# A change to a kernel

A Trainium2 kernel in raw Bass. Each change is traced through the code before it is run; then its result is given, and at the end why.

## The inputs

The reference program's inputs, by name, type and shape:

~~~text
x: float32 [16, 256, 256]
ctx_1024: float32 [16, 256, 256]
mask_BxS2_bk1: bool [16, 256]
L0_attn_A: float32 [64, 64]
L0_attn_Bm: float32 [256, 64]
L0_attn_W_imp: float32 [256, 64]
L0_attn_W_router: float32 [64, 256]
L0_attn_compress: float32 [64, 256, 128]
L0_attn_K: float32 [8192, 128]
L0_attn_V: float32 [8192, 256]
L0_xattn_Wq: float32 [256, 1024]
L0_xattn_Wkv: float32 [256, 2048]
L0_xattn_Wo: float32 [1024, 256]
L0_xattn_bo: float32 [256]
L0_ffn_controller: float32 [256, 32, 4]
L0_ffn_f1: float32 [256, 32, 4, 32]
L0_ffn_bias: float32 [32, 4, 32]
L0_ffn_f2: float32 [32, 4, 32, 256]
~~~

## The kernel

This version passes the check below. Parts that the changes do not touch are left out, as marked.

~~~python
from contextlib import ExitStack
import numpy as np
import concourse.bass as bass
from concourse import mybir
F32 = mybir.dt.float32
F32R = mybir.dt.float32r
U32 = mybir.dt.uint32
U8 = mybir.dt.uint8
ALU = mybir.AluOpType
ACT = mybir.ActivationFunctionType
AX = mybir.AxisListType.X
P = 128
B, S, D = 16, 256, 256
KT = D // P
TT = S // P
SD = 64
NC = 64
R = 128
NK = 8192
TOPK = 8
STW = 1024
H, DH = 16, 64
INNER = H * DH
NP = H // 2
GT = 32
SLOTS = 128
F = 32
NG = B * S // GT
NT = B * S // P
NQ = SLOTS // 4
RAD = 16
EPS = 1e-5
K_SCALE = float(R) ** -0.5
A_SCALE = float(DH) ** -0.5
E_LO, E_HI = float(np.exp(np.float32(-5.0))), float(np.exp(np.float32(5.0)))
PRE_PE = {k: n + 1 for n, k in enumerate(("scan1", "scan2", "hproj", "imp_pe", "impT_pe", "nw_pe", "nws_pe"))}
PRE_DVE = {k: n + 1 for n, k in enumerate(("scan1_evac", "scan2_evac", "hm_evac", "imp_max", "imp_sm", "uw_done",
                                           "nw_evac", "nd_done"))}
CB = 512
CH = 2048
NCH = NK // CH
PER = CH // CB
SCORES = NK // CB
NEX = 6
def turn_jobs(c):
    cross, mid, prep, out = (0 <= c + n < B for n in (0, 1, 2, -1))
    jobs = []
    if cross:
        jobs += [("K", c, j) for j in range(4)]
    if out:
        jobs += [("WO", c - 1, t) for t in range(TT)]
    if cross:
        jobs += [("Q", c, j) for j in range(4)]
    if prep:
        jobs += [("q", c + 2, 0)]
    if cross:
        jobs += [("PV", c, p) for p in range(NP)]
    if mid:
        jobs += [("V", c + 1, j) for j in range(4)]
    return jobs
JOB = {key: n for n, key in enumerate(key for c in range(-2, B + 1) for key in turn_jobs(c))}
def build(nc, x, xT, ctxT, mcol, A, AT, BmT, WimpT, WrT, comp, KmT, V, Wq, Wk, Wv, Wo, bo, ctrl, f1, fb, f2,
          ident, tie, cidx, out):
    rsc = nc.dram_tensor("den_scratch", [4, P, S], F32, kind="Internal").ap()
    scd = nc.dram_tensor("shared_compress", [B * KT, P * R], F32, kind="Internal").ap()
    x2d = nc.dram_tensor("x2_scratch", [B * S, D], F32, kind="Internal").ap()
    with ExitStack() as ctx:
        names = {}
        def sem(name):
            if name not in names:
                names[name] = ctx.enter_context(nc.semaphore(name))
            return names[name]
        def sb(stack, name, shape, dt=F32):
            return stack.enter_context(nc.sbuf_tensor(name, shape, dt))
        def ps(name, cols):
            return ctx.enter_context(nc.psum_tensor(name, [P, cols], F32))
# ... lines 77 to 82 left out
        neghalf = sb(ctx, "neghalf", [P, 2])
# ... lines 84 to 118 left out
        xt = sb(work, "xT_in", [P, KT, S])
        sct = sb(work, "sc_in", [P, KT, R])
        qth = [sb(work, f"qT_hi{i}", [P, S], F32R) for i in range(2)]
        qtl = [sb(work, f"qT_lo{i}", [P, S], F32R) for i in range(2)]
# ... lines 123 to 134 left out
        acc = sb(work, "x_sum", [P, TT, D])
# ... lines 136 to 141 left out
        ve2 = sb(work, "ln2_var", [P, TT])
        rs2 = sb(work, "ln2_rstd", [P, TT])
# ... lines 144 to 154 left out
        U = 4
# ... lines 156 to 191 left out
        scd_v = scd.rearrange("(b k) (p r) -> b p k r", k=KT, r=R)
        xn_v = x.rearrange("(b t p) d -> b t p d", p=P, t=TT)
# ... lines 194 to 199 left out
        def wait_apart(eng, name, v):
            if not isinstance(v, int):
                if eng not in spare:
                    spare[eng] = eng.alloc_register("wait_value")
                eng.reg_mov(spare[eng], v)
                v = spare[eng]
            eng.wait_ge(sem("v_const"), 1)
            eng.wait_ge(sem(name), v)
        def need(eng, name, v):
            if v > 0:
                eng.wait_ge(sem(name), v)
        def job_bank(key):
            return pp[JOB[key] % 2]
        def job_free(eng, key):
            need(eng, f"proj_free{JOB[key] % 2}", JOB[key] // 2)
        def job_full(eng, key):
            need(eng, f"proj_full{JOB[key] % 2}", JOB[key] // 2 + 1)
        def job_done(eng, key):
            need(eng, f"proj_free{JOB[key] % 2}", JOB[key] // 2 + 1)
        def full(key):
            return sem(f"proj_full{JOB[key] % 2}")
        def free(key):
            return sem(f"proj_free{JOB[key] % 2}")
        def score_block(c, e):
            n = 2 * SCORES * c + 3 * SCORES + e
            return n, n // (2 * SCORES), n // SCORES % TT, n % SCORES
        TURNS = range(-3, B + 1)
        class Step:
            def __init__(self, turn, u):
                self.turn, self.u = turn, u
                self.whole = not isinstance(turn, int)
                self.n = turn * U + u
            def has(self, k):
                return self.whole or 0 <= self.n + k < NT
            def buf(self, k):
                return (self.u + k) % U
            def at(self, k):
                return self.n + k
            def w(self, eng, name, k, per=1):
                v = (self.n + k + 1) * per
                if not isinstance(v, int) or v > 0:
                    eng.wait_ge(sem(name), v)
            def wbuf(self, eng, name, k, per=16):
                v = (self.turn + (self.u + k) // U + 1) * per
                if not isinstance(v, int) or v > 0:
                    eng.wait_ge(sem(f"{name}{self.buf(k)}"), v)
        def steps(eng, body):
            for n in range(-U, U):
                body(Step(n // U, n % U))
            with eng.Fori(1, NT // U - 1) as i:
                for u in range(U):
                    body(Step(i, u))
            for n in range(NT - U, NT + U):
                body(Step(n // U, n % U))
# ... lines 254 to 256 left out
        def apart(eng):
            eng.wait_ge(sem("v_const"), 1)
        STAGES = [(KmT, c, kh[:, c * STW:(c + 1) * STW], kl[:, c * STW:(c + 1) * STW]) for c in range(NK // STW)]
        STAGES += [(w, k, wh[:, n, k, :], wl[:, n, k, :]) for n, w in enumerate((Wq, Wk, Wv)) for k in range(KT)]
        NCS = P * R // 512
        @block.sync
        def _(sp):
# ... lines 264 to 284 left out
            for c in TURNS:
                m, a, p = c + 1, c + 2, c - 1
                if 0 <= m < B:
                    need(sp, "ctx_lo", m)
                    sp.dma_start(ct[:, :, :], ctxT[:, :, m * S:(m + 1) * S]).then_inc(sem("ct_in"), 16)
                    need(sp, "x1_done", TT * m)
                    sp.dma_start(acc[:, 1, :], xn_v[m, 1]).then_inc(sem("xn_in1"), 16)
                if 0 <= a + 1 < B:
                    if a >= 0:
                        job_full(sp, ("q", a, 0))
                    sp.dma_start(xt[:, :, :], xT[:, :, (a + 1) * S:(a + 2) * S]).then_inc(sem("xt_in"), 16)
                    sp.dma_start(sct[:, :, :], scd_v[a + 1]).then_inc(sem("sct_in"), 16)
                if 0 <= p < B:
                    need(sp, "x2_done", p + 1)
                    sp.dma_start(x2_v[p], x1[p % 2][:, :, :]).then_inc(sem("x2_stored"), 16)
                if 0 <= a < B:
                    need(sp, "x1_done", TT * (a - 1) + 1)
                    sp.dma_start(acc[:, 0, :], xn_v[a, 0]).then_inc(sem("xn_in0"), 16)
                if 0 <= c < B:
                    for h in range(2):
                        n = 2 * c + h
                        need(sp, "rden_done", n + 1)
                        sp.dma_start(rsc[n % 4], rden).then_inc(sem("rden_stored"), 16)
                        sp.wait_ge(sem("rden_stored"), 16 * (n + 1))
                        need(sp, "sim_full", NP * c + 4 * h + 4)
                        for o in range(2):
                            for e in range(2):
                                sp.dma_start(kt[64 * o:64 * o + 64, 4 * h + e:4 * h + e + 3:2, :],
                                             rsc_v[n % 4, o, :, e, 0, :].unsqueeze(0).to_broadcast([64, 2, S]))\
                                    .then_inc(sem("rb_in"), 16)
            sp.wait_ge(sem("x2_stored"), 16 * B)
            sp.dma_start(ctr[:, :, :], ctrl).then_inc(sem("e_const"), 16)
            sp.dma_start(tiet[:, :], tie).then_inc(sem("e_const"), 16)
            sp.dma_start(fbt[:, :], fb).then_inc(sem("e_const"), 16)
            def quad_load(t):
                if t.has(3):
                    t.w(sp, "ffn2_pe", -1)
                    u = t.buf(3)
                    sp.dma_start(f1q[u][:, :, :], f1[:, :, bass.ts(t.at(3), P)]).then_inc(sem(f"fq_in{u}"), 16)
                    sp.dma_start(f2q[u][:, :], f2[t.at(3)]).then_inc(sem(f"fq_in{u}"), 16)
            def tile_load(t):
                if t.has(3):
                    t.w(sp, "xbT_pe", -1)
                    t.w(sp, "x2_hi", -1)
                    t.w(sp, "x2_lo", -1)
                    u = t.buf(3)
                    sp.dma_start(xb[u][:, :], x2_t[t.at(3)]).then_inc(sem(f"xb_in{u}"), 16)
            def tile_again(t):
                if t.has(3):
                    t.w(sp, "sum3", -1)
                    u = t.buf(3)
                    sp.dma_start(xc[u][:, :], x2_t[t.at(3)]).then_inc(sem(f"xc_in{u}"), 16)
# ... lines 337 to 341 left out
        def _(pe):
            def mm(o, l, r, start=True, stop=True):
                return nc.tensor.matmul(o, l, r, start=start, stop=stop, skip_group_check=True)
            def mm3(o, lh, ll, rh, rl, first, last):
                mm(o, lh, rh, start=first, stop=False)
                mm(o, lh, rl, start=False, stop=False)
                return mm(o, ll, rh, start=False, stop=last)
# ... lines 349 to 419 left out
            def score(c, e):
                n, batch, tile, r = score_block(c, e)
                if not 0 <= batch < B:
                    return
                if e % SCORES == 0:
                    job_done(pe, ("q", batch, 0))
                need(pe, "score_evac", n - 2)
                kc, tc = slice(r * CB, (r + 1) * CB), slice(tile * P, (tile + 1) * P)
                hi, lo = qth[batch % 2][:, tc], qtl[batch % 2][:, tc]
                mm3(scb[n % 3], hi, lo, kh[:, kc], kl[:, kc], True, True).then_inc(sem("score_full"), 1)
            def project(key, weight, cols, rh, rl):
                job_free(pe, key)
                for o in range(2):
                    cs = slice(cols + o * P, cols + (o + 1) * P)
                    for k in range(KT):
                        last = mm3(job_bank(key)[:, o * S:(o + 1) * S], wh[:, weight, k, cs], wl[:, weight, k, cs],
                                   rh[:, k, :], rl[:, k, :], k == 0, k == KT - 1)
                last.then_inc(full(key), 1)
            def x1_transpose(batch, tile):
                need(pe, "x1_done", TT * batch + tile + 1)
                if tile == 0:
                    need(pe, "exp_done", H * batch)
                else:
                    need(pe, "exp_done", H * batch - 1)
                for k in range(KT):
                    last = nc.tensor.transpose(sp_[tile][:, k * P:(k + 1) * P],
                                               x1[batch % 2][:, tile, k * P:(k + 1) * P], idn[:, :])
                last.then_inc(sem("x1T_pe"), 1)
            def sims(c, p):
                if p == 0:
                    for j in range(4):
                        job_done(pe, ("K", c, j))
                        job_done(pe, ("Q", c, j))
                need(pe, "exp_done", H * c + 2 * p)
                for k in range(KT):
                    for o in range(2):
                        r = slice(64 * o, 64 * o + 64)
                        last = mm(sp_[o][:, k * S:(k + 1) * S], kt[r, p, k * P:(k + 1) * P], qt[r, p, :])
                last.then_inc(sem("sim_full"), 1)
# ... lines 459 to 479 left out
                    last.then_inc(sem("den_full"), 1)
            for c in TURNS:
                m, a, p = c + 1, c + 2, c - 1
                cross, mid, prep, out = (0 <= b < B for b in (c, m, a, p))
                if cross:
                    need(pe, "ctx_lo", c + 1)
                for j in range(4):
                    if cross:
                        project(("K", c, j), 1, 2 * j * P, cth, ctl)
                    score(c, j)
                if cross:
                    x1_transpose(c, 1)
                for tile in range(TT):
                    if out:
                        key = ("WO", p, tile)
# ... lines 495 to 506 left out
                        project(("Q", c, j), 0, 2 * j * P, x1h, x1l)
                    score(c, 8 + j)
                if prep:
                    key = ("q", a, 0)
                    need(pe, "xt_in", 16 * (a + 1))
                    need(pe, "sct_in", 16 * (a + 1))
                    job_free(pe, key)
                    for k in range(KT):
                        last = mm(job_bank(key)[:, 0:S], sct[:, k, :], xt[:, k, :], k == 0, k == KT - 1)
# ... lines 516 to 536 left out
                    score(c, 28 + j)
                if mid:
                    x1_transpose(m, 0)
            def select(t):
                if t.has(2):
                    u = t.buf(2)
                    t.wbuf(pe, "xb_in", 2)
                    t.w(pe, "bd_done", -2)
                    for k in range(KT):
                        last = nc.tensor.transpose(e_small[u][:, k * P:(k + 1) * P], xb[u][:, k * P:(k + 1) * P],
                                                   idn[:, :])
                    last.then_inc(sem("xbT_pe"), 1)
                if t.has(1):
                    u = t.buf(1)
                    t.w(pe, "xbT_evac", 1)
                    for k in range(KT):
                        last = mm(e_small[u][:, 256:384], ctr[:, k, :], xbt[u][:, k, :], start=(k == 0),
                                  stop=(k == KT - 1))
                    last.then_inc(sem("logit_pe"), 1)
                if t.has(0):
                    u = t.buf(0)
                    t.w(pe, "perm_done", 0)
                    nc.tensor.transpose(e_small[u][:, 384:512], pm[u][:, :, :].rearrange("p g t -> p (g t)"),
                                        idn[:, :]).then_inc(sem("perm_pe"), 1)
                if t.has(-1):
                    u = t.buf(-1)
                    t.w(pe, "bd_done", -1)
                    t.w(pe, "x2_lo", -1)
                    t.w(pe, "disp_act", -3)
                    t.w(pe, "disp_dve", -3)
                    rhs = bd[u][:, :, :].rearrange("p g s -> p (g s)")
                    for k in range(KT):
                        mm(e_disp[2 * (u % 2) + k], xbh[u][:, k * P:(k + 1) * P], rhs, True, False)
                        last = mm(e_disp[2 * (u % 2) + k], xbl[u][:, k * P:(k + 1) * P], rhs, False, True)
                    last.then_inc(sem("disp_pe"), 1)
# ... lines 572 to 627 left out
        def _(act):
# ... lines 629 to 658 left out
            def weights8(batch, tile):
                need(act, "idx_done", TT * batch + tile + 1)
                nc.scalar.activation(w8[:, tile, :], v8[:, tile, :], ACT.Exp, bias=nb[:, tile:tile + 1], scale=K_SCALE,
                                     accum_out=wsum[:, tile, 0:1]).then_inc(sem("w8_exp"), 1)
            def score_out(c, e):
                n, batch, tile, r = score_block(c, e)
                if not 0 <= batch < B:
                    return
                need(act, "score_full", n + 1)
                if n % PER == 0:
                    need(act, "cand_done", n // PER - 1)
                i = n % PER
                nc.scalar.copy(srow[n // PER % 2][:, i * CB:(i + 1) * CB], scb[n % 3]).then_inc(sem("score_evac"), 1)
            def x1_hi(batch, tile):
                need(act, "x1T_pe", TT * batch + tile + 1)
                nc.scalar.copy(x1h[:, :, tile * P:(tile + 1) * P],
                               sp_[tile][:, 0:D].rearrange("p (k s) -> p k s", k=KT)).then_inc(sem("x1_hi"), 1)
            def heads_out(key, to):
                job_full(act, key)
                nc.scalar.copy(to, job_bank(key)[:, :]).then_inc(free(key), 1)
            for c in TURNS:
                m, a, p = c + 1, c + 2, c - 1
                cross, mid, prep, out = (0 <= b < B for b in (c, m, a, p))
                for j in range(4):
                    if cross:
                        need(act, "ot_done", 2 * (c - 1) + 1 + j // 2)
                        heads_out(("K", c, j), kt[:, 2 * j:2 * j + 2, :].rearrange("p a s -> p (a s)"))
                    score_out(c, j)
                if mid:
                    weights8(m, 0)
                if cross:
                    x1_hi(c, 1)
                for e in range(4, 8):
                    score_out(c, e)
                for j in range(4):
                    if cross:
                        heads_out(("Q", c, j), qt[:, 2 * j:2 * j + 2, :].rearrange("p a s -> p (a s)"))
                    score_out(c, 8 + j)
                if prep:
                    job_full(act, ("q", a, 0))
                    nc.scalar.copy(qth[a % 2][:, :], job_bank(("q", a, 0))[:, 0:S]).then_inc(sem("q_hi"), 1)
                for n in range(NP):
                    if cross:
                        need(act, "sim_full", NP * c + n + 1)
                        for o in range(2):
                            i = H * c + 2 * n + o
                            need(act, "den_full", (i - NEX) // 4 + 1)
                            nc.scalar.activation(ex[i % NEX][:, :, :].rearrange("p k s -> p (k s)"), sp_[o][:, :],
                                                 ACT.Exp, scale=A_SCALE).then_inc(sem("exp_done"), 1)
                    score_out(c, 12 + 2 * n)
                    score_out(c, 13 + 2 * n)
                    if cross and n:
                        key = ("PV", c, n - 1)
                        job_full(act, key)
                        nc.scalar.copy(qt[:, n - 1, :], job_bank(key)[:, 0:S]).then_inc(free(key), 1)
                    if mid and n == 1:
                        need(act, "ct_in", 16 * (m + 1))
                        nc.scalar.copy(cth[:, :, :], ct[:, :, :]).then_inc(sem("ctx_hi"), 1)
                    if mid and n == 5:
                        weights8(m, 1)
                if cross:
                    key = ("PV", c, NP - 1)
                    job_full(act, key)
                    nc.scalar.copy(qt[:, NP - 1, :], job_bank(key)[:, 0:S]).then_inc(free(key), 1)
                for j in range(4):
                    if mid:
                        heads_out(("V", m, j), vv[:, j // 2, 512 * (j % 2):512 * (j % 2) + 512])
                    score_out(c, 28 + j)
                if mid:
                    x1_hi(m, 0)
            def select(t):
                if t.has(2):
                    u = t.buf(2)
                    t.w(act, "xbT_pe", 2)
                    t.w(act, "logit_pe", -2)
                    nc.scalar.copy(xbt[u][:, :, :].rearrange("p k s -> p (k s)"), e_small[u][:, 0:256])\
                        .then_inc(sem("xbT_evac"), 1)
                    t.w(act, "disp_pe", -2)
                    t.w(act, "x2_lo", -2)
                    nc.scalar.copy(xbh[u][:, :], xb[u][:, :]).then_inc(sem("x2_hi"), 1)
                if t.has(0):
                    u = t.buf(0)
                    t.w(act, "perm_pe", 0)
                    t.w(act, "disp_pe", -4)
                    for g in range(4):
                        r = slice(GT * g, GT * (g + 1))
                        last = nc.scalar.copy(bd[u][r, g, :], e_small[u][r, 384:512])
                    last.then_inc(sem("bd_done"), 1)
                if t.has(-1):
                    apart(act)
                    t.w(act, "disp_pe", -1)
                    dst = dtt[:, 0, :, bass.ts(t.at(-1), 4)].rearrange("p s g -> p g s")
                    nc.scalar.copy(dst, e_disp[2 * (t.buf(-1) % 2)].rearrange("p (g s) -> p g s", g=4))\
                        .then_inc(sem("disp_act"), 1)
# ... lines 753 to 800 left out
        def _(dve):
            def after(name, ins, n):
                ins.then_inc(sem(name), 1)
                dve.wait_ge(sem(name), n)
# ... lines 805 to 877 left out
            def own(ins):
                n_own[0] += 1
                ins.then_inc(sem("own"), 1)
                dve.wait_ge(sem("own"), n_own[0])
            def candidates(c, s):
                g = NCH * TT * c + 3 * NCH + s
                batch, tile, i = g // (NCH * TT), g // NCH % TT, g % NCH
                if not 0 <= batch < B:
                    return
                cs = slice(8 * i, 8 * i + 8)
                need(dve, "score_evac", PER * (g + 1))
                own(nc.vector.max(cv[:, tile, cs], srow[g % 2][:, :]))
                nc.vector.max_index(ci[:, tile, cs], cv[:, tile, cs], srow[g % 2][:, :]).then_inc(sem("cand_done"), 1)
            def merge(batch, tile):
                need(dve, "cand_done", NCH * (TT * batch + tile + 1))
                need(dve, "rden_stored", 32 * (batch - 1))
                own(nc.vector.max(v8[:, tile, :], cv[:, tile, :]))
                nc.vector.tensor_scalar(nb[:, tile:tile + 1], v8[:, tile, 0:1], -K_SCALE, None, ALU.mult)
                own(nc.vector.max_index(p8[:, :], v8[:, tile, :], cv[:, tile, :]))
                nc.vector.tensor_tensor(cf[:, :], ci[:, tile, :], cix[:, 0, :], ALU.add)
                own(nc.vector.tensor_tensor(eq[:, :, :], cix[:, 1, :].unsqueeze(1).to_broadcast([P, TOPK, NCH * 8]),
                                            p8[:, :].unsqueeze(2).to_broadcast([P, TOPK, NCH * 8]), ALU.is_equal))
                own(nc.vector.tensor_tensor(eq[:, :, :], eq[:, :, :],
                                            cf[:, :].unsqueeze(1).to_broadcast([P, TOPK, NCH * 8]), ALU.mult))
                with nc.allow_low_precision(reason="one index below 2^24 and zeros: exact"):
                    nc.vector.tensor_reduce(i8[:, tile, :], eq[:, :, :], AX, ALU.add).then_inc(sem("idx_done"), 1)
            def value_sum(batch, tile, ks):
                if ks[0] == 0:
                    need(dve, "w8_exp", TT * batch + tile + 1)
                    own(nc.vector.reciprocal(wsum[:, tile, 1:2], wsum[:, tile, 0:1]))
                    own(nc.vector.tensor_scalar(w8[:, tile, :], w8[:, tile, :], wsum[:, tile, 1:2], None, ALU.mult))
                    need(dve, f"xn_in{tile}", 16 * (batch + 1))
                    need(dve, "vg_in", 16 * TOPK * (TT * batch + tile + 1))
                for k in ks:
                    own(nc.vector.scalar_tensor_tensor(acc[:, tile, :], vg[:, k, :], w8[:, tile, k:k + 1],
                                                       acc[:, tile, :], ALU.mult, ALU.add))
                if ks[-1] == TOPK - 1:
                    own(nc.vector.bn_stats(st[:, tile, :], acc[:, tile, :]))
                    own(nc.vector.bn_aggr(ag[:, tile, :], st[:, tile, :]))
                    nc.vector.tensor_scalar(ve[:, tile:tile + 1], ag[:, tile, 1:2], EPS, None, ALU.add)\
                        .then_inc(sem("sum_done"), 1)
            def value_norm(batch, tile):
                need(dve, "rstd1", TT * batch + tile + 1)
                need(dve, "x2_stored", 16 * (batch - 1))
                nc.vector.tensor_scalar(x1[batch % 2][:, tile, :], acc[:, tile, :], ag[:, tile, 0:1],
                                        rs[:, tile:tile + 1], ALU.subtract, ALU.mult).then_inc(sem("x1_done"), 1)
            def x1_lo(batch, tile):
                need(dve, "x1_hi", TT * batch + tile + 1)
                ts = slice(tile * P, (tile + 1) * P)
                nc.vector.tensor_tensor(x1l[:, :, ts], sp_[tile][:, 0:D].rearrange("p (k s) -> p k s", k=KT),
                                        x1h[:, :, ts].bitcast(F32), ALU.subtract).then_inc(sem("x1_lo"), 1)
            def den_inverse(c, h):
                n = 2 * c + h
                need(dve, "den_full", 2 * n + 2)
                need(dve, "rden_stored", 16 * n)
                need(dve, "idx_done", TT * min(c + 1, B - 1) + 2)
                nc.vector.reciprocal(rden, den).then_inc(sem("rden_done"), 1)
            for c in TURNS:
                m, a, p = c + 1, c + 2, c - 1
                cross, mid, prep, out = (0 <= b < B for b in (c, m, a, p))
                if cross:
                    x1_lo(c, 1)
                candidates(c, 0)
                if mid:
                    value_sum(m, 0, range(0, 4))
                if out:
                    z = x1[p % 2]
                    need(dve, "bo_done", p + 1)
                    for tile in range(TT):
                        key = ("WO", p, tile)
                        job_full(dve, key)
                        nc.vector.tensor_tensor(z[:, tile, :], job_bank(key)[:, 0:D], z[:, tile, :], ALU.add)\
                            .then_inc(free(key), 1)
                    for tile in range(TT):
                        job_done(dve, ("WO", p, tile))
                        own(nc.vector.bn_stats(st2[:, tile, :], z[:, tile, :]))
                        own(nc.vector.bn_aggr(ag2[:, tile, :], st2[:, tile, :]))
                    nc.vector.tensor_scalar(ve2[:, :], ag2[:, :, 1], EPS, None, ALU.add).then_inc(sem("sum2_done"), 1)
                candidates(c, 1)
                if mid:
                    value_sum(m, 0, range(4, TOPK))
                candidates(c, 2)
                if prep:
                    key = ("q", a, 0)
                    need(dve, "q_hi", a + 1)
                    nc.vector.tensor_tensor(qtl[a % 2][:, :], job_bank(key)[:, 0:S], qth[a % 2][:, :].bitcast(F32),
                                            ALU.subtract).then_inc(free(key), 1)
                candidates(c, 3)
                if mid:
                    merge(m, 1)
                if out:
                    need(dve, "rstd2", p + 1)
                    for tile in range(TT):
                        last = nc.vector.tensor_scalar(z[:, tile, :], z[:, tile, :], ag2[:, tile, 0:1],
                                                       rs2[:, tile:tile + 1], ALU.subtract, ALU.mult)
                    last.then_inc(sem("x2_done"), 1)
                candidates(c, 4)
                if mid:
                    value_norm(m, 0)
                candidates(c, 5)
                if cross:
                    den_inverse(c, 0)
                candidates(c, 6)
                if mid:
                    value_sum(m, 1, range(TOPK))
                if cross:
                    den_inverse(c, 1)
                candidates(c, 7)
                if mid:
                    value_norm(m, 1)
                if prep:
                    merge(a, 0)
                if mid:
                    x1_lo(m, 0)
            def select(t):
                if t.has(1):
                    u = t.buf(1)
                    t.w(dve, "logit_pe", 1)
                    t.w(dve, "perm_kept", -3)
                    src = e_small[u][:, 256:384].rearrange("p (g t) -> p g t", t=GT)
                    nc.vector.tensor_tensor(lg[u][:, :, :], src, tiet[:, :].unsqueeze(1).to_broadcast([P, 4, GT]),
                                            ALU.add).then_inc(sem("logits"), 1)
                    t.w(dve, "logits", 1)
                    nc.vector.tensor_reduce(mx[u][:, :], lg[u][:, :, :], AX, ALU.max).then_inc(sem("logit_max"), 1)
                    t.w(dve, "logit_max", 1)
                    t.w(dve, "perm_pe", -3)
                    nc.vector.tensor_tensor(pm[u][:, :, :], lg[u][:, :, :],
                                            mx[u][:, :].unsqueeze(2).to_broadcast([P, 4, GT]), ALU.is_equal)\
                        .then_inc(sem("perm_done"), 1)
                    apart(dve)
                    t.w(dve, "perm_done", 1)
                    nc.vector.tensor_copy(pma[:, bass.ts(t.at(1), P)], pm[u][:, :, :].rearrange("p g t -> p (g t)"))\
                        .then_inc(sem("perm_kept"), 1)
                if t.has(-1):
                    apart(dve)
                    t.w(dve, "disp_pe", -1)
                    dst = dtt[:, 1, :, bass.ts(t.at(-1), 4)].rearrange("p s g -> p g s")
                    nc.vector.tensor_copy(dst, e_disp[2 * (t.buf(-1) % 2) + 1].rearrange("p (g s) -> p g s", g=4))\
                        .then_inc(sem("disp_dve"), 1)
# ... lines 1017 to 1085 left out
        def _(pool):
            for n, (src, c, hi, lo) in enumerate(STAGES):
                pool.wait_ge(sem("stage_hi"), n + 1)
                nc.gpsimd.tensor_tensor(lo, stg[n % 2][:, :], hi.bitcast(F32), ALU.subtract)\
                    .then_inc(sem("stage_split"), 1)
            pool.wait_ge(sem("main_ready"), 1)
            def gather(batch, tile, ks):
                if ks[0] == 0:
                    need(pool, "sum_done", TT * batch + tile)
                    need(pool, "idx_done", TT * batch + tile + 1)
                for k in ks:
                    pool.indirect_dma_start(out=vg[:, k, :], out_offset=None, in_=V_rows,
                                            in_offset=bass.IndirectOffsetOnAxis(ap=i8[:, tile, k:k + 1], axis=0))\
                        .then_inc(sem("vg_in"), 16)
            def rstd1(batch, tile):
                need(pool, "sum_done", TT * batch + tile + 1)
                nc.gpsimd.tensor_tensor(rs[:, tile:tile + 1], ve[:, tile:tile + 1], neghalf[:, 0:1], ALU.pow)\
                    .then_inc(sem("rstd1"), 1)
            for c in TURNS:
                m, a, p = c + 1, c + 2, c - 1
                cross, mid, prep, out = (0 <= b < B for b in (c, m, a, p))
                if mid:
                    gather(m, 0, range(TOPK))
                if cross:
                    need(pool, "x1T_pe", TT * (c + 1))
                    for tile in range(TT):
                        last = nc.gpsimd.tensor_tensor(x1[c % 2][:, tile, :], x1[c % 2][:, tile, :], bob[:, :], ALU.add)
                    last.then_inc(sem("bo_done"), 1)
                if mid:
                    rstd1(m, 0)
                for h in range(H):
                    if cross:
                        i = H * c + h
                        need(pool, "exp_done", i + 1)
                        for k in range(KT):
                            last = nc.gpsimd.tensor_scalar(ex[i % NEX][:, k, :], ex[i % NEX][:, k, :], ub[:, k, c:c + 1],
                                                           E_LO, ALU.min, ALU.max)
                        last.then_inc(sem("clip_done"), 1)
                    if out and h == 3:
                        need(pool, "sum2_done", p + 1)
                        nc.gpsimd.tensor_tensor(rs2[:, :], ve2[:, :], neghalf[:, :], ALU.pow).then_inc(sem("rstd2"), 1)
                    if mid and h == 5:
                        need(pool, "ctx_hi", m + 1)
                        nc.gpsimd.tensor_tensor(ctl[:, :, :], ct[:, :, :], cth[:, :, :].bitcast(F32), ALU.subtract)\
                            .then_inc(sem("ctx_lo"), 1)
                    if mid and h >= 8:
                        gather(m, 1, (h - 8,))
                if mid:
                    rstd1(m, 1)
                for half in range(2):
                    if cross:
                        need(pool, "rb_in", 64 * (2 * c + half + 1))
                        for n in (4 * half + 2, 4 * half + 3):
                            job_done(pool, ("PV", c, n))
                        hs = slice(4 * half, 4 * half + 4)
                        nc.gpsimd.tensor_tensor(qt[:, hs, :], qt[:, hs, :], kt[:, hs, :], ALU.mult)\
                            .then_inc(sem("ot_done"), 1)
            def select(t):
                if t.has(2):
                    u = t.buf(2)
                    t.w(pool, "x2_hi", 2)
                    t.w(pool, "disp_pe", -2)
                    nc.gpsimd.tensor_tensor(xbl[u][:, :], xb[u][:, :], xbh[u][:, :].bitcast(F32), ALU.subtract)\
                        .then_inc(sem("x2_lo"), 1)
            def combine(t):
                if t.has(-1):
                    u = t.buf(-1)
                    t.w(pool, "var3", -1)
                    nc.gpsimd.tensor_tensor(rs3[u][:, :], ve3[u][:, :], neghalf[:, 0:1], ALU.pow)\
                        .then_inc(sem("rstd3"), 1)
                if t.has(-2):
                    u = t.buf(-2)
                    t.w(pool, "out_done", -2)
                    pool.dma_start(out_t[t.at(-2)], oo[u][:, :]).then_inc(sem(f"out_stored{u}"), 16)
# ... lines 1160 to 1164 left out
def kernel(**inp):
# ... lines 1166 to 1168 left out
    def tiled(w):
        n = w.shape[1]
        return w.reshape(KT, P, n).transpose(1, 0, 2)
# ... lines 1172 to 1180 left out
        "xT": tiled(x.T),
# ... lines 1182 to 1206 left out
    for name, v in arrays.items():
        v = np.ascontiguousarray(v)
        feed[f"in_{name}"] = v
        args.append(nc.dram_tensor(f"in_{name}", v.shape, _mybir.dt.from_np(v.dtype), kind="ExternalInput").ap())
    o = nc.dram_tensor("out_x3", (B * S, D), _mybir.dt.float32, kind="ExternalOutput").ap()
# ... lines 1212 to 1215 left out
~~~

## The check

Each version is built for the chip and then run in the instruction-level simulator with its race detector on. The run must end, and the outputs must be finite and agree with the reference within bounds. A version can fail by a data race, a semaphore race, a deadlock, NaN or inf, wrong values, a read of memory that it has not written, or a refusal by the build. The simulator fills memory that was never written with NaN and refuses most reads of bytes that still belong to an earlier tile.

## Change 1, to the kernel above

~~~diff
--- before.py
+++ after.py
@@ -42,8 +42,9 @@
 PER = CH // CB
 SCORES = NK // CB
 NEX = 6
+AHEAD = 12
 def turn_jobs(c):
-    cross, mid, prep, out = (0 <= c + n < B for n in (0, 1, 2, -1))
+    cross, mid, prep, out = (0 <= c + n < B for n in (0, 1, 3, -1))
     jobs = []
     if cross:
         jobs += [("K", c, j) for j in range(4)]
@@ -52,13 +53,13 @@
     if cross:
         jobs += [("Q", c, j) for j in range(4)]
     if prep:
-        jobs += [("q", c + 2, 0)]
+        jobs += [("q", c + 3, 0)]
     if cross:
         jobs += [("PV", c, p) for p in range(NP)]
     if mid:
         jobs += [("V", c + 1, j) for j in range(4)]
     return jobs
-JOB = {key: n for n, key in enumerate(key for c in range(-2, B + 1) for key in turn_jobs(c))}
+JOB = {key: n for n, key in enumerate(key for c in range(-3, B + 1) for key in turn_jobs(c))}
 def build(nc, x, xT, ctxT, mcol, A, AT, BmT, WimpT, WrT, comp, KmT, V, Wq, Wk, Wv, Wo, bo, ctrl, f1, fb, f2,
           ident, tie, cidx, out):
     rsc = nc.dram_tensor("den_scratch", [4, P, S], F32, kind="Internal").ap()
@@ -221,9 +222,9 @@
         def free(key):
             return sem(f"proj_free{JOB[key] % 2}")
         def score_block(c, e):
-            n = 2 * SCORES * c + 3 * SCORES + e
+            n = 2 * SCORES * c + 3 * SCORES + AHEAD + e
             return n, n // (2 * SCORES), n // SCORES % TT, n % SCORES
-        TURNS = range(-3, B + 1)
+        TURNS = range(-4, B + 1)
         class Step:
             def __init__(self, turn, u):
                 self.turn, self.u = turn, u
@@ -287,22 +288,20 @@
                 if 0 <= m < B:
                     need(sp, "ctx_lo", m)
                     sp.dma_start(ct[:, :, :], ctxT[:, :, m * S:(m + 1) * S]).then_inc(sem("ct_in"), 16)
-                    need(sp, "x1_done", TT * m)
-                    sp.dma_start(acc[:, 1, :], xn_v[m, 1]).then_inc(sem("xn_in1"), 16)
-                if 0 <= a + 1 < B:
-                    if a >= 0:
-                        job_full(sp, ("q", a, 0))
-                    sp.dma_start(xt[:, :, :], xT[:, :, (a + 1) * S:(a + 2) * S]).then_inc(sem("xt_in"), 16)
-                    sp.dma_start(sct[:, :, :], scd_v[a + 1]).then_inc(sem("sct_in"), 16)
                 if 0 <= p < B:
                     need(sp, "x2_done", p + 1)
                     sp.dma_start(x2_v[p], x1[p % 2][:, :, :]).then_inc(sem("x2_stored"), 16)
+                if 0 <= a + 2 < B:
+                    if a + 1 >= 0:
+                        job_full(sp, ("q", a + 1, 0))
+                    sp.dma_start(xt[:, :, :], xT[:, :, (a + 2) * S:(a + 3) * S]).then_inc(sem("xt_in"), 16)
+                    sp.dma_start(sct[:, :, :], scd_v[a + 2]).then_inc(sem("sct_in"), 16)
                 if 0 <= a < B:
                     need(sp, "x1_done", TT * (a - 1) + 1)
                     sp.dma_start(acc[:, 0, :], xn_v[a, 0]).then_inc(sem("xn_in0"), 16)
-                if 0 <= c < B:
-                    for h in range(2):
-                        n = 2 * c + h
+                for h in range(2):
+                    n = 2 * c + h
+                    if 0 <= c < B:
                         need(sp, "rden_done", n + 1)
                         sp.dma_start(rsc[n % 4], rden).then_inc(sem("rden_stored"), 16)
                         sp.wait_ge(sem("rden_stored"), 16 * (n + 1))
@@ -312,6 +311,9 @@
                                 sp.dma_start(kt[64 * o:64 * o + 64, 4 * h + e:4 * h + e + 3:2, :],
                                              rsc_v[n % 4, o, :, e, 0, :].unsqueeze(0).to_broadcast([64, 2, S]))\
                                     .then_inc(sem("rb_in"), 16)
+                    if h == 0 and 0 <= a < B:
+                        need(sp, "x1_done", TT * a)
+                        sp.dma_start(acc[:, 1, :], xn_v[a, 1]).then_inc(sem("xn_in1"), 16)
             sp.wait_ge(sem("x2_stored"), 16 * B)
             sp.dma_start(ctr[:, :, :], ctrl).then_inc(sem("e_const"), 16)
             sp.dma_start(tiet[:, :], tie).then_inc(sem("e_const"), 16)
@@ -421,7 +423,7 @@
                 n, batch, tile, r = score_block(c, e)
                 if not 0 <= batch < B:
                     return
-                if e % SCORES == 0:
+                if tile == 0 and r == 0:
                     job_done(pe, ("q", batch, 0))
                 need(pe, "score_evac", n - 2)
                 kc, tc = slice(r * CB, (r + 1) * CB), slice(tile * P, (tile + 1) * P)
@@ -437,10 +439,7 @@
                 last.then_inc(full(key), 1)
             def x1_transpose(batch, tile):
                 need(pe, "x1_done", TT * batch + tile + 1)
-                if tile == 0:
-                    need(pe, "exp_done", H * batch)
-                else:
-                    need(pe, "exp_done", H * batch - 1)
+                need(pe, "exp_done", H * batch + tile - 1)
                 for k in range(KT):
                     last = nc.tensor.transpose(sp_[tile][:, k * P:(k + 1) * P],
                                                x1[batch % 2][:, tile, k * P:(k + 1) * P], idn[:, :])
@@ -480,15 +479,13 @@
                     last.then_inc(sem("den_full"), 1)
             for c in TURNS:
                 m, a, p = c + 1, c + 2, c - 1
-                cross, mid, prep, out = (0 <= b < B for b in (c, m, a, p))
+                cross, mid, prep, out = (0 <= b < B for b in (c, m, a + 1, p))
                 if cross:
                     need(pe, "ctx_lo", c + 1)
                 for j in range(4):
                     if cross:
                         project(("K", c, j), 1, 2 * j * P, cth, ctl)
                     score(c, j)
-                if cross:
-                    x1_transpose(c, 1)
                 for tile in range(TT):
                     if out:
                         key = ("WO", p, tile)
@@ -507,9 +504,9 @@
                         project(("Q", c, j), 0, 2 * j * P, x1h, x1l)
                     score(c, 8 + j)
                 if prep:
-                    key = ("q", a, 0)
-                    need(pe, "xt_in", 16 * (a + 1))
-                    need(pe, "sct_in", 16 * (a + 1))
+                    key = ("q", a + 1, 0)
+                    need(pe, "xt_in", 16 * (a + 2))
+                    need(pe, "sct_in", 16 * (a + 2))
                     job_free(pe, key)
                     for k in range(KT):
                         last = mm(job_bank(key)[:, 0:S], sct[:, k, :], xt[:, k, :], k == 0, k == KT - 1)
@@ -537,6 +534,7 @@
                     score(c, 28 + j)
                 if mid:
                     x1_transpose(m, 0)
+                    x1_transpose(m, 1)
             def select(t):
                 if t.has(2):
                     u = t.buf(2)
@@ -677,26 +675,25 @@
                 job_full(act, key)
                 nc.scalar.copy(to, job_bank(key)[:, :]).then_inc(free(key), 1)
             for c in TURNS:
-                m, a, p = c + 1, c + 2, c - 1
-                cross, mid, prep, out = (0 <= b < B for b in (c, m, a, p))
+                m, a = c + 1, c + 2
+                cross, mid, prep = (0 <= b < B for b in (c, m, a + 1))
                 for j in range(4):
                     if cross:
                         need(act, "ot_done", 2 * (c - 1) + 1 + j // 2)
                         heads_out(("K", c, j), kt[:, 2 * j:2 * j + 2, :].rearrange("p a s -> p (a s)"))
                     score_out(c, j)
-                if mid:
-                    weights8(m, 0)
-                if cross:
-                    x1_hi(c, 1)
                 for e in range(4, 8):
                     score_out(c, e)
                 for j in range(4):
                     if cross:
                         heads_out(("Q", c, j), qt[:, 2 * j:2 * j + 2, :].rearrange("p a s -> p (a s)"))
                     score_out(c, 8 + j)
+                    if mid and j == 1:
+                        weights8(m, 1)
                 if prep:
-                    job_full(act, ("q", a, 0))
-                    nc.scalar.copy(qth[a % 2][:, :], job_bank(("q", a, 0))[:, 0:S]).then_inc(sem("q_hi"), 1)
+                    key = ("q", a + 1, 0)
+                    job_full(act, key)
+                    nc.scalar.copy(qth[(a + 1) % 2][:, :], job_bank(key)[:, 0:S]).then_inc(sem("q_hi"), 1)
                 for n in range(NP):
                     if cross:
                         need(act, "sim_full", NP * c + n + 1)
@@ -714,8 +711,6 @@
                     if mid and n == 1:
                         need(act, "ct_in", 16 * (m + 1))
                         nc.scalar.copy(cth[:, :, :], ct[:, :, :]).then_inc(sem("ctx_hi"), 1)
-                    if mid and n == 5:
-                        weights8(m, 1)
                 if cross:
                     key = ("PV", c, NP - 1)
                     job_full(act, key)
@@ -724,8 +719,11 @@
                     if mid:
                         heads_out(("V", m, j), vv[:, j // 2, 512 * (j % 2):512 * (j % 2) + 512])
                     score_out(c, 28 + j)
+                    if 0 <= a < B and j == 1:
+                        weights8(a, 0)
                 if mid:
                     x1_hi(m, 0)
+                    x1_hi(m, 1)
             def select(t):
                 if t.has(2):
                     u = t.buf(2)
@@ -880,7 +878,7 @@
                 ins.then_inc(sem("own"), 1)
                 dve.wait_ge(sem("own"), n_own[0])
             def candidates(c, s):
-                g = NCH * TT * c + 3 * NCH + s
+                g = NCH * TT * c + 3 * NCH + AHEAD // PER + s
                 batch, tile, i = g // (NCH * TT), g // NCH % TT, g % NCH
                 if not 0 <= batch < B:
                     return
@@ -890,7 +888,7 @@
                 nc.vector.max_index(ci[:, tile, cs], cv[:, tile, cs], srow[g % 2][:, :]).then_inc(sem("cand_done"), 1)
             def merge(batch, tile):
                 need(dve, "cand_done", NCH * (TT * batch + tile + 1))
-                need(dve, "rden_stored", 32 * (batch - 1))
+                need(dve, "rden_stored", 32 * (batch - 2 + tile))
                 own(nc.vector.max(v8[:, tile, :], cv[:, tile, :]))
                 nc.vector.tensor_scalar(nb[:, tile:tile + 1], v8[:, tile, 0:1], -K_SCALE, None, ALU.mult)
                 own(nc.vector.max_index(p8[:, :], v8[:, tile, :], cv[:, tile, :]))
@@ -930,16 +928,16 @@
                 n = 2 * c + h
                 need(dve, "den_full", 2 * n + 2)
                 need(dve, "rden_stored", 16 * n)
-                need(dve, "idx_done", TT * min(c + 1, B - 1) + 2)
+                need(dve, "idx_done", min(TT * (c + 2) + 1, TT * B))
                 nc.vector.reciprocal(rden, den).then_inc(sem("rden_done"), 1)
             for c in TURNS:
                 m, a, p = c + 1, c + 2, c - 1
-                cross, mid, prep, out = (0 <= b < B for b in (c, m, a, p))
-                if cross:
-                    x1_lo(c, 1)
+                cross, mid, attn, prep, out = (0 <= b < B for b in (c, m, a, a + 1, p))
+                if mid:
+                    value_sum(m, 0, range(TOPK))
                 candidates(c, 0)
                 if mid:
-                    value_sum(m, 0, range(0, 4))
+                    merge(m, 1)
                 if out:
                     z = x1[p % 2]
                     need(dve, "bo_done", p + 1)
@@ -948,47 +946,44 @@
                         job_full(dve, key)
                         nc.vector.tensor_tensor(z[:, tile, :], job_bank(key)[:, 0:D], z[:, tile, :], ALU.add)\
                             .then_inc(free(key), 1)
+                candidates(c, 1)
+                if out:
                     for tile in range(TT):
                         job_done(dve, ("WO", p, tile))
                         own(nc.vector.bn_stats(st2[:, tile, :], z[:, tile, :]))
                         own(nc.vector.bn_aggr(ag2[:, tile, :], st2[:, tile, :]))
                     nc.vector.tensor_scalar(ve2[:, :], ag2[:, :, 1], EPS, None, ALU.add).then_inc(sem("sum2_done"), 1)
-                candidates(c, 1)
-                if mid:
-                    value_sum(m, 0, range(4, TOPK))
                 candidates(c, 2)
                 if prep:
-                    key = ("q", a, 0)
-                    need(dve, "q_hi", a + 1)
-                    nc.vector.tensor_tensor(qtl[a % 2][:, :], job_bank(key)[:, 0:S], qth[a % 2][:, :].bitcast(F32),
-                                            ALU.subtract).then_inc(free(key), 1)
-                candidates(c, 3)
-                if mid:
-                    merge(m, 1)
+                    key = ("q", a + 1, 0)
+                    need(dve, "q_hi", a + 2)
+                    nc.vector.tensor_tensor(qtl[(a + 1) % 2][:, :], job_bank(key)[:, 0:S],
+                                            qth[(a + 1) % 2][:, :].bitcast(F32), ALU.subtract).then_inc(free(key), 1)
                 if out:
                     need(dve, "rstd2", p + 1)
                     for tile in range(TT):
                         last = nc.vector.tensor_scalar(z[:, tile, :], z[:, tile, :], ag2[:, tile, 0:1],
                                                        rs2[:, tile:tile + 1], ALU.subtract, ALU.mult)
                     last.then_inc(sem("x2_done"), 1)
-                candidates(c, 4)
+                candidates(c, 3)
                 if mid:
                     value_norm(m, 0)
+                    value_sum(m, 1, range(TOPK))
+                candidates(c, 4)
+                if attn:
+                    merge(a, 0)
+                if cross:
+                    den_inverse(c, 0)
+                if mid:
+                    value_norm(m, 1)
                 candidates(c, 5)
                 if cross:
-                    den_inverse(c, 0)
+                    den_inverse(c, 1)
                 candidates(c, 6)
-                if mid:
-                    value_sum(m, 1, range(TOPK))
-                if cross:
-                    den_inverse(c, 1)
                 candidates(c, 7)
                 if mid:
-                    value_norm(m, 1)
-                if prep:
-                    merge(a, 0)
-                if mid:
                     x1_lo(m, 0)
+                    x1_lo(m, 1)
             def select(t):
                 if t.has(1):
                     u = t.buf(1)
@@ -1103,16 +1098,19 @@
                     .then_inc(sem("rstd1"), 1)
             for c in TURNS:
                 m, a, p = c + 1, c + 2, c - 1
-                cross, mid, prep, out = (0 <= b < B for b in (c, m, a, p))
+                cross, mid, attn, out = (0 <= b < B for b in (c, m, a, p))
                 if mid:
-                    gather(m, 0, range(TOPK))
+                    rstd1(m, 0)
                 if cross:
                     need(pool, "x1T_pe", TT * (c + 1))
                     for tile in range(TT):
                         last = nc.gpsimd.tensor_tensor(x1[c % 2][:, tile, :], x1[c % 2][:, tile, :], bob[:, :], ALU.add)
                     last.then_inc(sem("bo_done"), 1)
                 if mid:
-                    rstd1(m, 0)
+                    gather(m, 1, range(TOPK))
+                if out:
+                    need(pool, "sum2_done", p + 1)
+                    nc.gpsimd.tensor_tensor(rs2[:, :], ve2[:, :], neghalf[:, :], ALU.pow).then_inc(sem("rstd2"), 1)
                 for h in range(H):
                     if cross:
                         i = H * c + h
@@ -1121,17 +1119,12 @@
                             last = nc.gpsimd.tensor_scalar(ex[i % NEX][:, k, :], ex[i % NEX][:, k, :], ub[:, k, c:c + 1],
                                                            E_LO, ALU.min, ALU.max)
                         last.then_inc(sem("clip_done"), 1)
-                    if out and h == 3:
-                        need(pool, "sum2_done", p + 1)
-                        nc.gpsimd.tensor_tensor(rs2[:, :], ve2[:, :], neghalf[:, :], ALU.pow).then_inc(sem("rstd2"), 1)
                     if mid and h == 5:
                         need(pool, "ctx_hi", m + 1)
                         nc.gpsimd.tensor_tensor(ctl[:, :, :], ct[:, :, :], cth[:, :, :].bitcast(F32), ALU.subtract)\
                             .then_inc(sem("ctx_lo"), 1)
-                    if mid and h >= 8:
-                        gather(m, 1, (h - 8,))
-                if mid:
-                    rstd1(m, 1)
+                    if mid and h == 9:
+                        rstd1(m, 1)
                 for half in range(2):
                     if cross:
                         need(pool, "rb_in", 64 * (2 * c + half + 1))
@@ -1140,6 +1133,8 @@
                         hs = slice(4 * half, 4 * half + 4)
                         nc.gpsimd.tensor_tensor(qt[:, hs, :], qt[:, hs, :], kt[:, hs, :], ALU.mult)\
                             .then_inc(sem("ot_done"), 1)
+                    if attn:
+                        gather(a, 0, range(4 * half, 4 * half + 4))
             def select(t):
                 if t.has(2):
                     u = t.buf(2)
~~~

### Trace

1. Hunks in order.
- `AHEAD = 12`; `turn_jobs` prep moves to c+3; `JOB` starts at c=-3: banks `pp`, `proj_full/free`.
- `score_block` n = 32c+60+e; `TURNS` from -4.
- SP: `xt/sct` load is for batch c+4, after the x2 store; the `acc[:,1]` load moves into the h loop, for batch c+2, behind `x1_done >= TT*a`.
- PE: `job_done(q)` at tile 0, r 0; `x1_transpose` waits `exp_done >= 16*batch+tile-1`; both transposes at turn end; q job for c+3.
- ACT: `weights8(m,1)` after score_out e=9; `weights8(a,0)` after e=29; both `x1_hi` at turn end.
- DVE: g = 8c+15+s; new thresholds in `merge` and `den_inverse`; reordered turn.
- Pool: `rstd1`, `gather`, `rstd2` moved. No new operands or tiles.

2. Score indices. At c=-2, n = e-4: batch 0 starts at e=4. In turn c, e=0..3 is batch c+1 tile 1, e=4..19 batch c+2 tile 0, e=20..31 batch c+2 tile 1. g = 8c+15+s equals n//4 for e=4s..4s+3, and needs `score_evac >= 32c+64+4s`, that is e=4s+3. `merge(m,1)` needs `cand_done >= 8c+16`, met by s=0. `merge(a,0)` needs 8c+20, met by s=4. Both stand right after those calls. Last: n=511 is c=14, e=3.

3. `qth/qtl`. ("q",0) is made in turn -3, where no score runs; first read at turn -2, e=4, behind `job_done`. In turn c the write to buffer (c+3)%2 replaces batch c+1, last read at e=3. The ACT copy waits `job_full(q)`, and that job follows score e=11 on PE, where matmuls complete in program order (the Trainium skill, TensorE: Matmul & The Clock Gate). DVE's write follows `q_hi`. `xt` loads: batch 0 in turn -4, batch c+4 behind `job_full(q, c+3)`; counts 16*(a+2) match batch c+3. Job order per turn is unchanged, so bank parity agrees across engines.

4. `x1_transpose`. Batch m, tile 0 needs `exp_done >= 16m-1`, tile 1 needs 16m. The last exp on `sp_[0]` is i=16c+14 (count 16m-1), on `sp_[1]` i=16c+15 (count 16m). Exact. Does `sims(m,0)` overwrite `sp_` before `x1_lo` reads it? It waits `job_done(Q)`; the Q projection reads `x1l`, and its wait on `x1_lo` lies in lines left out. The code there already had to cover both tiles before Q, since `project` reads the whole `x1h, x1l`. Do `x1_hi(m,1)` on ACT and `x1_lo(m,0)` on DVE share a bank? They read `sp_[1]` and `sp_[0]`, each 512 columns wide; the allocation is left out.

5. `acc` and `vg`. `acc[:,1]` for batch a waits `x1_done >= 2a`, which is `value_norm(a-1,1)`, its last reader. For a=0 (turn -2) no wait is needed. `value_sum` waits `xn_in1 >= 16*(batch+1)`; the next load on that semaphore waits on `value_norm` of the same batch, so the count is unambiguous. `gather(m,1)` waits `sum_done >= 2m+1`, `gather(a,0)` waits `sum_done >= 2a`, each the previous reader of `vg`. Order of `vg_in`: (0,0),(0,1),(1,0), matching 128*(2*batch+tile+1).

6. Deadlock, first part of a middle turn c.
- DVE `value_sum(m,0)`: needs `weights8(m,0)` and `gather(m,0)` from turn c-1. That gather's second half follows `rb_in` half 1 on Pool; SP issues it after `den_inverse(c-1,1)`, earlier on DVE, and after the `acc[:,1]` wait, met by `value_norm(m-1,1)`, also earlier. Open path.
- ACT K copies wait `ot_done` of turn c-1, same path. s=0 then runs, `merge(m,1)` needs `rden_stored >= 32c`, all of batch c-1.
- WO adds precede s=1. The WO part of PE (495 to 506) is left out. If PE issues scores 4..7 around the WO jobs, they need evac of e=4; `score_out` e=4 has i=0, g=8c+16, needs `cand_done >= 8c+15`, given by s=7 of the previous turn. `bo_done` of p came in the previous turn. No cycle.
- `weights8(m,1)` needs `merge(m,1)`, which needs only e≤3.
- DVE q-lo after s=2 (e≤11), then `rstd2`: Pool order is `rstd1(m,0)`, bo, `gather(m,1)`, `rstd2`, all fed by DVE work already done. Clips start afterwards.

7. Deadlock, exp loop. s=3 needs e=15 (ACT after n=1). `value_norm(m,0)` needs `x2_stored >= 16c`; SP's store of p follows `x2_done` and only the `ct` load, whose `ctx_lo >= m` is from turn c-1. `value_sum(m,1)` has its inputs. s=4 needs e=19 (n=3); e=16 needs `cand_done` of s=2. `den_inverse(c,0)` needs `den_full >= 4c+2`, heads 0..7, and `idx_done >= 2c+5`, which is `merge(c+2,0)` just before; at c=14,15 the min gives 32, set by `merge(15,1)` in turn 14. Does `den_full` for group 1 depend on DVE later than s=4? The PE exp loop is left out; scores up to e=23 need `cand_done` of s=3 only, and e=24 needs s=4. Then `value_norm(m,1)` needs `rstd1(m,1)` at Pool h=9: exp i=9 (n=4), with ACT past e=19; h=5 needs `ctx_hi`, n=1. Reachable. s=5 needs e=23. `den_inverse(c,1)` needs `den_full >= 4c+4`: all exps, so ACT past e=25 (and PE perhaps e=27, needing evac of e=24), all needing only s=4. If `den` is reused, PE's half 1 waits on `rden_done` of half 0, earlier. e=28 needs s=5, done before. `rden_stored >= 16n` for h=1 comes from SP h=0, preceded by `job_full(q)` and `x1_done >= 2c+3` (`value_norm(m,0)`). s=6, s=7 follow; `weights8(a,0)` needs `merge(a,0)`. Transposes need `value_norm(m,1)`, earlier than s=5. No cycle found.

8. `merge` against `rden`. The waits suggest `rden` shares bytes with `eq`; the declaration is left out. `merge(a,0)` waits 32*(a-2)=32c, the stores of batch c-1, and precedes `den_inverse(c,0)`, which waits on its `idx_done`. `merge(m,1)` waits 32c as well, the latest stores at that point. `merge(a,0)` rewriting `eq, p8, cf` after `merge(m,1)` is ordered through intervening `own` waits.

9. Small tiles. `merge(a,0)` writes `v8, nb, i8` tile 0: `weights8(m,0)` was awaited in `value_sum(m,0)`, and gathers through `vg_in`. `weights8(a,0)` writes `w8[:,0]` after `idx_done` of a merge that follows `value_sum(m,0)`; tile 1 likewise, across the turn. `cv` tile 1 for batch c+2 is written from s=5, after `merge(m,1)`. `rs[:,tile]` is rewritten behind `sum_done` of the next batch, later on DVE than `value_norm`. The removed `x1_done` wait on SP guarded only the moved load. `value_norm(m,1)` writes `x1[m%2]` behind `x2_stored`, and bo waits `x1T_pe >= 2c+2`, from turn c-1.

10. Weighing. No certain fault follows from the printed lines. The riskiest new accesses are the end-of-turn transposes into `sp_`, closed by `need(pe, "exp_done", H * batch + tile - 1)`, and `den_inverse(c,1)` ahead of s=6, which does not block scores before e=28. Residual risk lies in the PE lines left out, as a deadlock or race. The forecast is a pass.

Verdict before the run: it passes the check (chance of passing: 77 in 100).

### Result

The version passed the check.

## Why change 1 passed

A near version deadlocked:

~~~text
DeadlockException: Deadlock detected!
simulate(): machine quiescent with 30 timeline(s) still parked — deadlock:
  core 0 I-12718: parked on SemWait { wait: SyncWait { sync_type: semaphore, id: 130, ant_name: Some("x2_stored"), wait_mode: sem_ge_imm, wait_value: Some(16), wait_reg: None }, receive_overhead_ns: 7 }
  core 0 I-15823: parked on SemWait { wait: SyncWait { sync_type: semaphore, id: 217, ant_name: Some("sum2_done"), wait_mode: sem_ge_imm, wait_value: Some(1), wait_reg: None }, receive_overhead_ns: 35 }
[cut]
~~~

From that version to this one:

~~~diff
--- before.py
+++ after.py
@@ -292,7 +292,4 @@
                     need(sp, "x2_done", p + 1)
                     sp.dma_start(x2_v[p], x1[p % 2][:, :, :]).then_inc(sem("x2_stored"), 16)
-                if 0 <= a < B:
-                    need(sp, "x1_done", TT * (a - 1) + 1)
-                    sp.dma_start(acc[:, 0, :], xn_v[a, 0]).then_inc(sem("xn_in0"), 16)
                 if 0 <= a + 2 < B:
                     if a + 1 >= 0:
@@ -300,4 +297,7 @@
                     sp.dma_start(xt[:, :, :], xT[:, :, (a + 2) * S:(a + 3) * S]).then_inc(sem("xt_in"), 16)
                     sp.dma_start(sct[:, :, :], scd_v[a + 2]).then_inc(sem("sct_in"), 16)
+                if 0 <= a < B:
+                    need(sp, "x1_done", TT * (a - 1) + 1)
+                    sp.dma_start(acc[:, 0, :], xn_v[a, 0]).then_inc(sem("xn_in0"), 16)
                 for h in range(2):
                     n = 2 * c + h
@@ -947,6 +947,4 @@
                         nc.vector.tensor_tensor(z[:, tile, :], job_bank(key)[:, 0:D], z[:, tile, :], ALU.add)\
                             .then_inc(free(key), 1)
-                if mid:
-                    value_norm(m, 0)
                 candidates(c, 1)
                 if out:
@@ -970,4 +968,5 @@
                 candidates(c, 3)
                 if mid:
+                    value_norm(m, 0)
                     value_sum(m, 1, range(TOPK))
                 candidates(c, 4)
~~~

The tightest place is DVE's wait in `value_norm`, `need(dve, "x2_stored", 16 * (batch - 1))`. For batch m = c+1 this is 16c, so it needs the store of batch p = c-1 in the same turn. SP issues that store behind `x2_done >= p + 1`. `x2_done` comes from DVE's own normalisation of `z`, which needs `rstd2`, which Pool gives only after `sum2_done`, again a DVE increment. The rule comes from the code, with the Trainium skill (PSUM — Partial Sum Buffer) stating that the VectorE queue is strict FIFO: a wait that stands ahead of the increment it depends on never clears.

This version places `value_norm(m, 0)` after `candidates(c, 3)`, so behind `last.then_inc(sem("x2_done"), 1)`.

The near version had `value_norm(m, 0)` before `candidates(c, 1)`, ahead of the `sum2_done` increment. Turn 0 waits for 0 and passes. In turn 1, m=2 and p=0. The message shows I-12718 parked on `x2_stored` 16, likely DVE in `value_norm(2, 0)`. It shows I-15823 parked on `sum2_done` 1, likely Pool before `rstd2`. Both values fit: 16*(2-1)=16 and p+1=1. The other move in the diff, the `acc[:, 0, :]` load on SP, stands behind the store that increments `x2_stored` in both versions and is not part of this cycle.

The pass is a simulator result. A run on the chip is not run.

The trace in hindsight. Step 7 decided it: it tied `x2_stored >= 16c` to SP's store behind `x2_done`, and step 6 had placed the wait on `rstd2` earlier on DVE. Step 10 ranked the `sp_` transposes and `den_inverse(c,1)` as riskiest; the near run failed at `value_norm(m, 0)` instead. Step 4 (the `x1_lo` wait, the `sp_` banks), step 6 (the WO part of PE), step 7 (the PE exp loop) and step 8 (`rden` sharing bytes with `eq`, a guess) rested on left-out lines. The pass settles, for the simulator, that these hold no deadlock or race. It does not confirm the guess in step 8.

To carry over. When work is reordered within one engine's turn in raw Bass, follow each moved wait, such as `x2_stored` in `value_norm`, through the other engines back to the increment that feeds it. If that increment is on the same engine, check that it stands earlier in the queue, at the first turn where the wait value is above zero.
